# A change to a kernel

A Trainium2 kernel in raw Bass. Each change is traced through the code before it is run; then its result is given, and at the end why.

## The inputs

From the reference program:

~~~python
kernel_name = 'mk_prb_d2_jaxref_r8_e8c3ec'
~~~

The reference program's inputs, by name, type and shape:

~~~text
L0_attn_x: float32 [8, 512, 128]
L0_attn_W_qkv: float32 [384, 128]
L0_attn_W_o: float32 [128, 128]
L0_attn_log_gamma: float32 [16]
L0_ffn_Wqkv: float32 [6, 128, 3072]
L0_ffn_q_scale: float32 [6, 64]
L0_ffn_k_scale: float32 [6, 64]
L0_ffn_Wo: float32 [6, 1024, 128]
L0_ffn_ln_g: float32 [6, 128]
L0_ffn_ln_b: float32 [6, 128]
L0_ffn_W1: float32 [6, 128, 682]
L0_ffn_b1: float32 [6, 682]
L0_ffn_W2: float32 [6, 341, 128]
L0_ffn_b2: float32 [6, 128]
L1_attn_wq_w: float32 [128, 128]
L1_attn_wq_b: float32 [128]
L1_attn_wk_w: float32 [128, 128]
L1_attn_wk_b: float32 [128]
L1_attn_wv_w: float32 [128, 128]
L1_attn_wv_b: float32 [128]
L1_attn_wo_w: float32 [128, 128]
L1_attn_wo_b: float32 [128]
L1_ffn_W_fc: float32 [512, 128]
L1_ffn_ln_w: float32 [512]
L1_ffn_ln_b: float32 [512]
L1_ffn_W_proj: float32 [128, 512]
~~~

## The kernel

This version passes the check below. Parts that the changes do not touch are left out, as marked.

~~~python
import concourse.bass as bass
from concourse import mybir
from contextlib import ExitStack
import numpy as np
FP32 = mybir.dt.float32
BF16 = mybir.dt.bfloat16
F32R = mybir.dt.float32r
ALU = mybir.AluOpType
ACT = mybir.ActivationFunctionType
AX = mybir.AxisListType
D = 128
SEQS = 8
L = 512
TOK = SEQS * L
CH = 512
TILE = 128
TPS = L // TILE
# ... lines 18 to 22 left out
QUADS = HEADS * SLOT // 128
# ... lines 24 to 30 left out
HID = 341
# ... lines 32 to 42 left out
def layernorm_stage(nc, ps, sem, tag, src, dst, ones, eps, src2=None):
    with ExitStack() as c:
# ... lines 45 to 53 left out
        with nc.Block() as block:
            @block.tensor
            def _(pe):
                with pe.Fori(0, SEQS) as i:
                    if src2 is not None:
                        pe.wait_ge(summed, i + 1)
                    nc.tensor.matmul(ps[:, bass.ds(i * CH, CH)], ones[:, :], src(i),
                                     start=True, stop=True).then_inc(mean_done, 1)
                with pe.Fori(0, SEQS) as i:
                    pe.wait_ge(squared, i + 1)
                    nc.tensor.matmul(ps[:, bass.ds(i * CH, CH)], ones[:, :], sq[:, bass.ds(i * CH, CH)],
                                     start=True, stop=True).then_inc(var_done, 1)
            @block.vector
            def _(dve):
# ... lines 68 to 70 left out
                with dve.Fori(0, SEQS) as i:
                    dve.wait_ge(mean_done, i + 1)
                    nc.vector.tensor_tensor(dst(i), src(i), ps[:, bass.ds(i * CH, CH)],
# ... lines 74 to 82 left out
            def _(act):
# ... lines 84 to 86 left out
                with act.Fori(0, SEQS) as i:
                    act.wait_ge(var_done, i + 1)
                    nc.scalar.activation(sd[:, bass.ds(i * CH, CH)], ps[:, bass.ds(i * CH, CH)], ACT.Sqrt,
                                         bias=eps[:, 0:1]).then_inc(std_done, 1)
def retention_stage(nc, ps, sem, w, xn, xr, eps):
    with ExitStack() as c:
        def sb(name, shape, dt=FP32):
            return c.enter_context(nc.sbuf_tensor(f"ret_{name}", shape, dt))
# ... lines 95 to 111 left out
        at = sb("at", [128, 2, TPS, L])
# ... lines 113 to 123 left out
        proj_done = sem("ret_proj_done")
# ... lines 125 to 137 left out
        PQ = [ps[:, 0:CH], ps[:, CH:2 * CH]]
        PS = [ps[:, (2 + j) * CH:(3 + j) * CH] for j in range(TPS)]
        PY = ps[:, 6 * CH:7 * CH]
        PO = ps[:, 7 * CH:8 * CH]
        NQK = 2 * QUADS
        UNITS = NQK + 2 * TPS
        with nc.Block() as block:
# ... lines 145 to 154 left out
            def _(pool):
# ... lines 156 to 160 left out
                with pool.Fori(1, SEQS) as b:
                    pool.wait_ge(proj_done, b * UNITS)
                    nc.gpsimd.tensor_copy(xcur[:, :], xn(b)).then_inc(x_ready, 1)
            @block.tensor
            def _(pe):
# ... lines 166 to 172 left out
                def weigh(b, h):
# ... lines 174 to 176 left out
                    for j in range(TPS):
                        pe.wait_ge(weights_done, (b * HEADS + h) * TPS + (j + 1))
                        last = nc.tensor.matmul(PY[r:r + SLOT, j * TILE:L], vp[:, j, h * SLOT:(h + 1) * SLOT],
                                                at[:, h % 2, j, 0:L - j * TILE],
# ... lines 181 to 183 left out
                with pe.Fori(0, SEQS) as b:
                    pe.wait_ge(x_ready, b + 1)
                    for u in range(UNITS):
                        if u == 0:
                            pe.wait_ge(ksq_done, b * TPS)
                        elif u == 1:
                            pe.wait_ge(v_ready, b * TPS)
                        elif u < NQK + 2:
# ... lines 192 to 194 left out
                        if u < NQK:
                            g = u // 2
                            nc.tensor.matmul(PQ[u % 2], (wq, wk)[u % 2][:, g * 128:(g + 1) * 128], xcur[:, :],
                                             start=True, stop=True).then_inc(proj_done, 1)
                        else:
                            t = (u - NQK) // 2
                            rhs, n = ((wkc, 128), (wv, 512))[u % 2]
                            nc.tensor.matmul(PQ[u % 2][:, 0:n], xcur[:, t * TILE:(t + 1) * TILE], rhs[:, :],
                                             start=True, stop=True).then_inc(proj_done, 1)
# ... lines 204 to 217 left out
            def _(dve):
# ... lines 219 to 239 left out
                with dve.Fori(0, SEQS) as b:
                    for u in range(UNITS):
# ... lines 242 to 247 left out
                        elif u % 2 == 0:
# ... lines 249 to 251 left out
                        else:
                            dve.wait_ge(proj_done, b * UNITS + (u + 1))
# ... lines 254 to 261 left out
                    for h in range(HEADS):
                        for j in range(TPS):
# ... lines 264 to 268 left out
                            nc.vector.tensor_tensor(at[:, h % 2, j, 0:n], PS[j][:, o:o + n], decay[:, h, 0:n],
# ... lines 270 to 273 left out
            def _(act):
# ... lines 275 to 282 left out
                with act.Fori(0, SEQS) as b:
                    for u in range(NQK):
                        act.wait_ge(proj_done, b * UNITS + (u + 1))
                        nc.scalar.activation((qt, kt)[u % 2][:, u // 2, :], PQ[u % 2], ACT.Copy)
                        nc.scalar.activation(rest[:, u, :], PQ[u % 2], ACT.Copy,
                                             scale=split[:, u % 2, 1:2]).then_inc(qk_read, 1)
                    for t in range(TPS):
                        act.wait_ge(proj_done, b * UNITS + (NQK + 2 * t + 1))
# ... lines 291 to 294 left out
                    for g in range(QUADS):
                        act.wait_ge(y_done, b * HEADS + 4 * (g + 1))
                        nc.scalar.activation(yt[:, g, :], PY, ACT.Copy).then_inc(y_read, 1)
def softmax_stage(nc, ps, sem, w, xn, xr, ident):
    with ExitStack() as c:
        def sb(name, shape, dt=FP32):
            return c.enter_context(nc.sbuf_tensor(f"sm_{name}", shape, dt))
# ... lines 302 to 311 left out
        raw = sb("raw", [128, 2 * QUADS, L])
# ... lines 313 to 324 left out
        proj_done = sem("sm_proj_done")
# ... lines 326 to 342 left out
        PQ = [ps[:, 0:CH], ps[:, CH:2 * CH]]
        PS = [ps[:, (2 + j) * CH:(3 + j) * CH] for j in range(TPS)]
        PY = ps[:, 6 * CH:7 * CH]
        PO = ps[:, 7 * CH:8 * CH]
        UNITS = NP + TPS
        with nc.Block() as block:
# ... lines 349 to 356 left out
            def _(pool):
                nc.gpsimd.memset(nmax[:, :, :, :], 0.0).then_inc(nmax_zero, 1)
                nc.gpsimd.tensor_copy(xcur[:, :], xn(0)).then_inc(x_ready, 1)
                with pool.Fori(0, SEQS) as b:
                    for i in range(2 * QUADS):
                        pool.wait_ge(proj_read, b * UNITS + 2 * (i + 1))
                        nc.gpsimd.tensor_tensor(raw[:, i, :], raw[:, i, :], part[:, i, :],
                                                ALU.add).then_inc(rot_ready, 1)
                    pool.wait_ge(proj_done, b * UNITS + UNITS)
# ... lines 366 to 368 left out
            def _(pe):
                def maxima(b, g):
# ... lines 371 to 373 left out
                    elif g == 1:
# ... lines 375 to 418 left out
                with pe.Fori(0, SEQS) as b:
                    pe.wait_ge(x_ready, b + 1)
                    for u in range(UNITS):
                        pe.wait_ge(proj_read, b * UNITS + max(u - 1, 0))
                        if u < NP:
                            g, kind = (u // 2) % QUADS, 2 * (u // (2 * QUADS)) + u % 2
                            nc.tensor.matmul(PQ[u % 2], wp[:, kind, g * 128:(g + 1) * 128], xcur[:, :],
                                             start=True, stop=True).then_inc(proj_done, 1)
                        else:
                            t = u - NP
                            nc.tensor.matmul(PQ[u % 2], xcur[:, t * TILE:(t + 1) * TILE], wv[:, :],
                                             start=True, stop=True).then_inc(proj_done, 1)
# ... lines 431 to 449 left out
            def _(dve):
                dve.wait_ge(loaded, 144)
                dve.wait_ge(nmax_zero, 1)
                with dve.Fori(0, SEQS) as b:
# ... lines 454 to 458 left out
                    for u in range(UNITS):
                        dve.wait_ge(proj_done, b * UNITS + (u + 1))
                        if u < NP:
                            g, kind = (u // 2) % QUADS, 2 * (u // (2 * QUADS)) + u % 2
                            nc.vector.scalar_tensor_tensor((raw, part)[u % 2][:, u // 2, :], PQ[u % 2],
# ... lines 464 to 494 left out
            def _(act):
                act.wait_ge(loaded, 144)
                with act.Fori(0, SEQS) as b:
                    for i in range(2 * QUADS):
                        act.wait_ge(rot_ready, b * 2 * QUADS + (i + 1))
                        nc.scalar.activation(qk[:, i, :], raw[:, i, :], ACT.Copy)
                        nc.scalar.activation(part[:, i, :], raw[:, i, :], ACT.Copy,
                                             scale=split[:, i // QUADS, 1:2]).then_inc(hi_ready, 1)
                    for h in range(HEADS):
# ... lines 504 to 508 left out
                        if h % 4 == 3:
                            g = h // 4
                            act.wait_ge(y_done, b * HEADS + (h + 1))
                            nc.scalar.activation(yt[:, g, :], PY, ACT.Copy).then_inc(y_read, 1)
def transformer_stage(nc, ps, sem, w, xa, xb, ones, eps, ident):
    with ExitStack() as c:
        def sb(name, shape, dt=FP32):
            return c.enter_context(nc.sbuf_tensor(f"tr_{name}", shape, dt))
        NQKV = TPS * SEQS + 1
        UNITS = 8
        QKV0 = 3 * INNER
        wqkv = sb("wqkv", [128, QKV0])
        wo = sb("wo", [128, PAIRS, 128])
        w1 = sb("w1", [128, 2 * HID])
        w2 = sb("w2", [128, HT, 128])
        b1 = sb("b1", [128, 2 * HT])
        b2 = sb("b2", [128, 1])
        lng = sb("lng", [128, 1])
        lnb = sb("lnb", [128, 1])
        qks = sb("qks", [128, 2, DH])
        base = sb("base", [128, 4, TPS, DH])
        rope = sb("rope", [128, 4, TPS, DH])
        identb = sb("identb", [128, 128], BF16)
        mask = sb("mask", [128, 2, PAIRS * 2 * WIN], BF16)
        half = sb("half", [128, 2 * HEADS])
        xs = sb("xs", [128, 2, WIN + TILE])
        va = sb("va", [128, 2, INNER])
        vb = sb("vb", [128, 2, INNER])
        qm = sb("qm", [128, 2, 4, CH])
        raw = sb("raw", [128, 4, CH])
        sqr = sb("sqr", [128, 2, CH])
        ss = sb("ss", [128, 2 * HEADS])
        rn = sb("rn", [128, 2, 2 * HEADS])
        qt = sb("qt", [128, PAIRS, TILE])
        kt = sb("kt", [128, 2, PAIRS, WIN + TILE])
        mx = sb("mx", [128, 2, PAIRS])
        nb = sb("nb", [128, 2, PAIRS])
        pw = sb("pw", [128, HEADS + 1, 2 * WIN])
        rs = sb("rs", [128, HEADS])
        rr = sb("rr", [128, HEADS])
        pt = sb("pt", [128, HEADS, TILE])
        on = sb("on", [128, INNER])
        ot = sb("ot", [128, PAIRS, L])
        xf = sb("xf", [128, TOK])
        hb = sb("hb", [128, 2, HT, CH])
        fsq = ot[:, :, :].rearrange("p a b -> p (a b)")
        fsd = qm[:, :, :, :].rearrange("p a b c -> p (a b c)")
        const_loaded = sem("tr_const_loaded")
        pe_passed = sem("tr_pe_passed")
        dve_passed = sem("tr_dve_passed")
        pool_passed = sem("tr_pool_passed")
        attn_loaded = sem("tr_attn_loaded")
        mlp_loaded = sem("tr_mlp_loaded")
        init_done = sem("tr_init_done")
        scales_done = sem("tr_scales_done")
        xs_ready = sem("tr_xs_ready")
        proj_done = sem("tr_proj_done")
        v_copied = sem("tr_v_copied")
        rot_done = sem("tr_rot_done")
        raw_ready = sem("tr_raw_ready")
        ksq_done = sem("tr_ksq_done")
        qsq_done = sem("tr_qsq_done")
        ss_done = sem("tr_ss_done")
        pool_step = sem("tr_pool_step")
        q_ready = sem("tr_q_ready")
        norms_ready = sem("tr_norms_ready")
        k_ready = sem("tr_k_ready")
        turn_done = sem("tr_turn_done")
        turn_read = sem("tr_turn_read")
        kprev_done = sem("tr_kprev_done")
        scores_done = sem("tr_scores_done")
        max_done = sem("tr_max_done")
        bias_ready = sem("tr_bias_ready")
        exp_done = sem("tr_exp_done")
        again_done = sem("tr_again_done")
        pv_done = sem("tr_pv_done")
        rsum_done = sem("tr_rsum_done")
        on_ready = sem("tr_on_ready")
        wo_done = sem("tr_wo_done")
        xb_ready = sem("tr_xb_ready")
        xf_ready = sem("tr_xf_ready")
        mean_done = sem("tr_mean_done")
        centered = sem("tr_centered")
        squared = sem("tr_squared")
        var_done = sem("tr_var_done")
        std_done = sem("tr_std_done")
        rstd_done = sem("tr_rstd_done")
        normed = sem("tr_normed")
        xn_ready = sem("tr_xn_ready")
        hid_done = sem("tr_hid_done")
        gelu_done = sem("tr_gelu_done")
# ... lines 600 to 606 stand in the diff
        TURNS = 10
        LTURNS = TURNS * TPS * SEQS + 4
        MLPU = 2 * HT
        attn_weights = ((wqkv[:, :], "tr_wqkv"), (wo[:, :, :].rearrange("p a b -> p (a b)"), "tr_wo"))
        mlp_weights = ((w1[:, :], "tr_w1"), (w2[:, :, :].rearrange("p a b -> p (a b)"), "tr_w2"),
                       (b1[:, :], "tr_b1"), (b2[:, :], "tr_b2"), (lng[:, :], "tr_lng"), (lnb[:, :], "tr_lnb"))
        CONST_LOADS = 48
        ATTN_LOADS = 16 * (len(attn_weights) + 1)
        MLP_LOADS = 16 * len(mlp_weights)
        def tile_heads(ap):
            return ap.rearrange("p (h d) -> p h d", d=DH)
        with nc.Block() as block:
            @block.sync
            def _(sp):
                sp.dma_start(base[:, :, :, :], w["c_xpos"]).then_inc(const_loaded, 16)
                sp.dma_start(identb[:, :], w["c_identb"]).then_inc(const_loaded, 16)
                sp.dma_start(mask[:, :, :], w["c_mask"]).then_inc(const_loaded, 16)
                with sp.Fori(0, DEPTH) as l:
                    sp.wait_ge(xb_ready, l * 2 * SEQS)
                    for dst, name in attn_weights:
                        sp.dma_start(dst, w[name][bass.ds(l * 128, 128), :]).then_inc(attn_loaded, 16)
                    sp.dma_start(qks[:, :, :].rearrange("p a b -> p (a b)"),
                                 w["tr_qks"][bass.ds(l * 128, 128), :]).then_inc(attn_loaded, 16)
                    sp.wait_ge(xa_ready, l * SEQS)
                    for dst, name in mlp_weights:
                        sp.dma_start(dst, w[name][bass.ds(l * 128, 128), :]).then_inc(mlp_loaded, 16)
            @block.gpsimd
            def _(pool):
                def square_k(q, i):
                    pool.wait_ge(raw_ready, q * 4 + (i + 1))
                    if i == 0:
                        pool.wait_ge(ss_done, q * 2)
                    nc.gpsimd.tensor_tensor(sqr[:, i, :], raw[:, 2 + i, :], raw[:, 2 + i, :],
                                            ALU.mult).then_inc(ksq_done, 1)
                def inverse_norms(q, par, i):
                    cols = slice(HEADS, 2 * HEADS) if i == 0 else slice(0, HEADS)
                    pool.wait_ge(ss_done, q * 2 + (i + 1))
                    stand_alone(pool, pool_passed)
                    nc.gpsimd.tensor_scalar(ss[:, cols], ss[:, cols], 1e-24, None, ALU.max).then_inc(pool_step, 1)
                    pool.wait_ge(pool_step, q * 5 + (2 + 2 * i))
                    nc.gpsimd.tensor_tensor(rn[:, par, cols], ss[:, cols], half[:, cols],
                                            ALU.pow).then_inc(pool_step, 1)
                    pool.wait_ge(pool_step, q * 5 + (3 + 2 * i))
                def finish(q, par):
                    pool.wait_ge(rot_done, q * 4 + 2)
                    nc.gpsimd.tensor_tensor(qm[:, 0, 2:4, :], qm[:, 0, 2:4, :], qm[:, 1, 2:4, :],
                                            ALU.add).then_inc(pool_step, 1)
                    inverse_norms(q, par, 0)
                    k3 = qm[:, 0, 2:4, :].rearrange("p a (h d) -> p (a h) d", d=DH)
                    nc.gpsimd.tensor_tensor(k3, k3, rn[:, par, HEADS:].unsqueeze(2).broadcast_to([128, HEADS, DH]),
                                            ALU.mult).then_inc(k_ready, 1)
                    pool.wait_ge(rot_done, q * 4 + 4)
                    nc.gpsimd.tensor_tensor(qm[:, 0, 0:2, :], qm[:, 0, 0:2, :], qm[:, 1, 0:2, :],
                                            ALU.add).then_inc(q_ready, 1)
                    inverse_norms(q, par, 1)
                    stand_alone(pool, pool_passed)
                    nc.gpsimd.tensor_scalar(rn[:, par, 0:HEADS], rn[:, par, 0:HEADS], 8.0, None,
                                            ALU.mult).then_inc(norms_ready, 1)
                nc.gpsimd.memset(half[:, :], -0.5).then_inc(init_done, 1)
                nc.gpsimd.memset(kt[:, :, :, :], 0.0).then_inc(init_done, 1)
                pool.wait_ge(init_done, 2)
                with pool.Fori(0, DEPTH) as l:
                    pool.wait_ge(exp_done, l * (HEADS * TPS * SEQS))
                    square_k(l * NQKV, 0)
                    square_k(l * NQKV, 1)
                    finish(l * NQKV, 0)
                    with pool.Fori(0, SEQS) as b:
                        for p in range(TPS):
                            q = l * NQKV + b * TPS + (p + 1)
                            n = (l * SEQS + b) * TPS + p
                            square_k(q, 0)
                            pool.wait_ge(exp_done, n * HEADS + 1)
                            stand_alone(pool, pool_passed)
                            nc.gpsimd.tensor_copy(pw[:, HEADS, :], pw[:, 0, :]).then_inc(again_done, 1)
                            square_k(q, 1)
# ... lines 682 to 699 stand in the diff
                    else:
                        pe.wait_ge(turn_read, base + (k - 1))
                    return PT[k % 2]
                def turn_qk(q, base, first=False):
                    for k in range(4):
                        bank = PT[k % 2] if first and k < 2 else turn(base, k)
                        pe.wait_ge((k_ready, q_ready)[k // 2], q + 1)
                        for i in range(4):
                            last = nc.tensor.transpose(bank[:, i * 128:(i + 1) * 128],
                                                       qm[:, 0, (k + 2) % 4, i * 128:(i + 1) * 128], ident[:, :])
# ... lines 710 to 716 stand in the diff
                            q = l * NQKV + b * TPS + p
                            seq = l * SEQS + b
                            n = seq * TPS + p
                            par = p % 2
                            t0 = l * LTURNS + b * (TPS * TURNS) + (p * TURNS + 4)
                            pe.wait_ge(exp_done, n * HEADS)
                            pe.wait_ge(max_done, n * 2)
                            for e in range(2):
                                nc.tensor.matmul(PS[e], identb[:, :], mask[:, min(p, 1), :], start=True, stop=False,
                                                 skip_group_check=True)
                            pe.wait_ge(turn_read, t0 - 2 if p else t0)
                            pe.wait_ge(kprev_done, q + 1)
                            stand_alone(pe, pe_passed)
                            for hp in range(PAIRS):
                                for e in range(2):
                                    r = slice(64 * e, 64 * e + 64)
                                    for wi in range(WPT):
                                        last = nc.tensor.matmul(
                                            PS[e][wi * WIN:(wi + 1) * WIN, hp * 2 * WIN:(hp + 1) * 2 * WIN],
                                            qt[r, hp, wi * WIN:(wi + 1) * WIN],
# ... lines 737 to 743 stand in the diff
                                if k == 3:
                                    pe.wait_ge(again_done, n + 1)
                                for i in range(4):
                                    h = 4 * k + i
                                    last = nc.tensor.transpose(bank[:, i * 128:(i + 1) * 128],
                                                               pw[:, h:h + 2, :].rearrange("p a b -> p (a b)"),
                                                               ident[:, :])
                                last.then_inc(turn_done, 1)
                            pe.wait_ge(on_ready, n * 2)
                            pe.wait_ge(v_copied, q * 4 + 4)
                            for up in range(2):
                                for hh in range(2):
                                    pe.wait_ge(turn_read, t0 + (4 if up else 2 + 2 * hh))
                                    stand_alone(pe, pe_passed)
                                    for h in range(8 * hh, 8 * hh + 8):
                                        for wi in (2 * up, 2 * up + 1):
                                            r = slice(64 * up, 64 * up + 64)
                                            last = nc.tensor.matmul(
                                                PV[hh][wi * WIN:(wi + 1) * WIN, (h % 8) * DH:(h % 8 + 1) * DH],
                                                pt[r, (h - up) % HEADS, wi * WIN:(wi + 1) * WIN],
                                                (vb, va)[wi % 2][r, par, h * DH:(h + 1) * DH], start=True, stop=True)
                                    if up:
                                        last.then_inc(pv_done, 1)
                            turn_qk(q + 1, t0 + 4)
                            for k in range(2):
                                bank = turn(t0, 8 + k)
                                pe.wait_ge(on_ready, n * 2 + (k + 1))
                                for i in range(4):
                                    a = (4 * k + i) * 128
                                    last = nc.tensor.transpose(bank[:, i * 128:(i + 1) * 128], on[:, a:a + 128],
                                                               ident[:, :])
                                last.then_inc(turn_done, 1)
                        for k in range(2):
                            pe.wait_ge(turn_read, l * LTURNS + b * (TPS * TURNS) + (TPS * TURNS + 4))
                            for hp in range(PAIRS):
                                last = nc.tensor.matmul(PT[k][:, 0:L // 2], wo[:, hp, :],
                                                        ot[:, hp, k * (L // 2):(k + 1) * (L // 2)],
                                                        start=(hp == 0), stop=(hp == PAIRS - 1))
                            last.then_inc(wo_done, 1)
                    with pe.Fori(0, SEQS) as i:
                        pe.wait_ge(xf_ready, l * SEQS + (i + 1))
                        nc.tensor.matmul(ps[:, bass.ds(i * CH, CH)], ones[:, :], xf[:, bass.ds(i * CH, CH)],
                                         start=True, stop=True).then_inc(mean_done, 1)
                    with pe.Fori(0, SEQS) as i:
                        pe.wait_ge(squared, l * SEQS + (i + 1))
                        nc.tensor.matmul(ps[:, bass.ds(i * CH, CH)], ones[:, :], fsq[:, bass.ds(i * CH, CH)],
                                         start=True, stop=True).then_inc(var_done, 1)
                    pe.wait_ge(mlp_loaded, (l + 1) * MLP_LOADS)
                    pe.wait_ge(std_done, (l + 1) * SEQS)
                    stand_alone(pe, pe_passed)
                    with pe.Fori(0, SEQS // 2) as i2:
                        for par in range(2):
                            i = i2 * 2 + par
                            ch = l * SEQS + i
                            pe.wait_ge(xn_ready, ch + 1)
                            for j in range(HT):
                                for kind in range(2):
                                    pe.wait_ge((gelu_done, hid_ready)[kind], ch * HT)
                                    at = (1 - kind) * HID + j * 128
                                    nc.tensor.matmul(ps[0:HW[j], (2 * j + kind) * CH:(2 * j + kind + 1) * CH],
                                                     w1[:, at:at + HW[j]], xf[:, bass.ds(i * CH, CH)],
                                                     start=True, stop=True).then_inc(hid_done, 1)
                            pe.wait_ge(xa_ready, ch - par)
                            for j in range(HT):
                                pe.wait_ge(hid_ready, ch * HT + (j + 1))
                                last = nc.tensor.matmul(PV[par], w2[0:HW[j], j, :], hb[0:HW[j], par, j, :],
                                                        start=(j == 0), stop=(j == HT - 1))
                            last.then_inc(mlp_done, 1)
            @block.vector
            def _(dve):
                def shift(par, b, t):
                    c0 = b * SEQP + (PAD + 1 + t * TILE - WIN)
                    nc.vector.tensor_copy(xs[0:64, par, :], xa[0:64, bass.ds(c0, WIN + TILE)]).then_inc(xs_ready, 1)
                    nc.vector.tensor_copy(xs[64:128, par, :],
                                          xa[64:128, bass.ds(c0 - 1, WIN + TILE)]).then_inc(xs_ready, 1)
# ... lines 819 to 825 stand in the diff
                    src = tile_heads(raw[:, u, :])
                    cos, sin = (rope[:, 2 * (u // 2) + s, p, :].unsqueeze(1) for s in range(2))
                    nc.vector.tensor_tensor(tile_heads(qm[:, 0, u, :]), src, cos.broadcast_to([128, 8, DH]), ALU.mult)
                    rot = tile_heads(qm[:, 1, u, :])
                    h = DH // 2
                    nc.vector.tensor_tensor(rot[:, :, 0:h], src[:, :, h:DH], sin[:, :, 0:h].broadcast_to([128, 8, h]),
                                            ALU.mult)
                    nc.vector.tensor_tensor(rot[:, :, h:DH], src[:, :, 0:h], sin[:, :, h:DH].broadcast_to([128, 8, h]),
                                            ALU.mult).then_inc(rot_done, 1)
                def sum_squares(q, i):
                    cols = slice(HEADS, 2 * HEADS) if i == 0 else slice(0, HEADS)
                    if i == 0:
                        dve.wait_ge(norms_ready, q)
                    dve.wait_ge((ksq_done, qsq_done)[i], q * 2 + 2)
                    nc.vector.tensor_reduce(ss[:, cols], sqr[:, :, :].rearrange("p a (h d) -> p (a h) d", d=DH),
                                            AX.X, ALU.add).then_inc(ss_done, 1)
                def take(q, par, p):
                    rotate(q, p, 0)
                    copy_v(q, par, 0)
                    rotate(q, p, 1)
                    copy_v(q, par, 1)
                    sum_squares(q, 0)
                    rotate(q, p, 2)
                    copy_v(q, par, 2)
                    copy_v(q, par, 3)
                    rotate(q, p, 3)
                dve.wait_ge(const_loaded, CONST_LOADS)
                with dve.Fori(0, DEPTH) as l:
                    dve.wait_ge(attn_loaded, (l + 1) * ATTN_LOADS)
                    h = DH // 2
                    for s in range(2):
                        row = qks[:, s, :].unsqueeze(1)
                        nc.vector.tensor_tensor(rope[:, 2 * s, :, :], base[:, 2 * s, :, :],
                                                row.broadcast_to([128, TPS, DH]), ALU.mult)
                        nc.vector.tensor_tensor(rope[:, 2 * s + 1, :, 0:h], base[:, 2 * s + 1, :, 0:h],
                                                row[:, :, h:DH].broadcast_to([128, TPS, h]), ALU.mult)
                        last = nc.vector.tensor_tensor(rope[:, 2 * s + 1, :, h:DH], base[:, 2 * s + 1, :, h:DH],
                                                       row[:, :, 0:h].broadcast_to([128, TPS, h]), ALU.mult)
                    last.then_inc(scales_done, 1)
                    dve.wait_ge(scales_done, l + 1)
                    dve.wait_ge(xa_ready, l * SEQS)
                    shift(0, 0, 0)
                    take(l * NQKV, 0, 0)
                    sum_squares(l * NQKV, 1)
                    with dve.Fori(0, SEQS) as b:
                        for p in range(TPS):
                            q = l * NQKV + b * TPS + p
                            seq = l * SEQS + b
                            n = seq * TPS + p
                            par = p % 2
                            dve.wait_ge(proj_done, q * UNITS)
                            shift(1 - par, b + (p + 1) // TPS, (p + 1) % TPS)
                            dve.wait_ge(scores_done, n + 1)
                            for e in range(2):
                                nc.vector.tensor_reduce(mx[:, e, :], PS[e].rearrange("p (h j) -> p h j", j=2 * WIN),
                                                        AX.X, ALU.max).then_inc(max_done, 1)
                            dve.wait_ge(max_done, n * 2 + 2)
                            dve.wait_ge(norms_ready, q + 1)
                            nc.vector.scalar_tensor_tensor(
                                nb[:, :, :], mx[:, :, :], -1.0,
                                rn[:, par, 0:HEADS].rearrange("p (h e) -> p e h", e=2), ALU.mult,
                                ALU.mult).then_inc(bias_ready, 1)
                            dve.wait_ge(pv_done, n * 2)
                            take(q + 1, 1 - par, (p + 1) % TPS)
                            dve.wait_ge(exp_done, n * HEADS + HEADS)
                            nc.vector.reciprocal(rr[:, :], rs[:, :]).then_inc(rsum_done, 1)
                            sum_squares(q + 1, 1)
                            dve.wait_ge(rsum_done, n + 1)
                            for hh in range(2):
                                dve.wait_ge(pv_done, n * 2 + (hh + 1))
                                nc.vector.tensor_tensor(
                                    tile_heads(on[:, hh * CH:(hh + 1) * CH]), tile_heads(PV[hh]),
                                    rr[:, hh * 8:(hh + 1) * 8].unsqueeze(2).broadcast_to([128, 8, DH]),
                                    ALU.mult).then_inc(on_ready, 1)
                        for k in range(2):
                            dve.wait_ge(wo_done, (l * SEQS + b) * 2 + (k + 1))
                            cols = bass.ds(b * SEQP + (PAD + 1 + k * (L // 2)), L // 2)
                            nc.vector.tensor_tensor(xb[:, cols], PT[k][:, 0:L // 2], xa[:, cols],
                                                    ALU.add).then_inc(xb_ready, 1)
                    dve.wait_ge(xb_ready, (l + 1) * 2 * SEQS)
                    stand_alone(dve, dve_passed)
                    with dve.Fori(0, SEQS) as i:
                        nc.vector.tensor_copy(xf[0:64, bass.ds(i * CH, CH)], xb[0:64, bass.ds(i * SEQP + (PAD + 1), L)])
                        nc.vector.tensor_copy(xf[64:128, bass.ds(i * CH, CH)],
                                              xb[64:128, bass.ds(i * SEQP + PAD, L)]).then_inc(xf_ready, 1)
                    with dve.Fori(0, SEQS) as i:
                        dve.wait_ge(mean_done, l * SEQS + (i + 1))
                        x = xf[:, bass.ds(i * CH, CH)]
                        nc.vector.tensor_tensor(x, x, ps[:, bass.ds(i * CH, CH)], ALU.subtract).then_inc(centered, 1)
                    with dve.Fori(0, SEQS) as i:
                        dve.wait_ge(std_done, l * SEQS + (i + 1))
                        s = fsd[:, bass.ds(i * CH, CH)]
                        nc.vector.reciprocal(s, s).then_inc(rstd_done, 1)
                    with dve.Fori(0, SEQS) as i:
                        dve.wait_ge(rstd_done, l * SEQS + (i + 1))
                        x = xf[:, bass.ds(i * CH, CH)]
                        nc.vector.tensor_tensor(x, x, fsd[:, bass.ds(i * CH, CH)], ALU.mult).then_inc(normed, 1)
                    with dve.Fori(0, SEQS // 2) as i2:
                        for par in range(2):
                            i = i2 * 2 + par
                            ch = l * SEQS + i
                            for j in range(HT):
                                dve.wait_ge(hid_done, ch * MLPU + (2 * j + 2))
                                dve.wait_ge(gelu_done, ch * HT + (j + 1))
                                o = hb[0:HW[j], par, j, :]
                                nc.vector.scalar_tensor_tensor(o, ps[0:HW[j], (2 * j + 1) * CH:(2 * j + 2) * CH],
                                                               b1[0:HW[j], j:j + 1], o, ALU.add,
                                                               ALU.mult).then_inc(hid_ready, 1)
                            dve.wait_ge(mlp_done, ch + 1)
                            cols = bass.ds(i * SEQP + (PAD + 1), L)
                            nc.vector.scalar_tensor_tensor(xa[:, cols], PV[par], b2[:, 0:1], xb[:, cols], ALU.add,
                                                           ALU.add).then_inc(xa_ready, 1)
            @block.scalar
            def _(act):
                def take_raw(q, i):
                    if i == 0:
# ... lines 942 to 948 stand in the diff
                        act.wait_ge(raw_ready, q * 4 + (i + 3))
                        nc.scalar.activation(sqr[:, i, :], raw[:, i, :], ACT.Square).then_inc(qsq_done, 1)
                def read_qk(par, base):
                    nc.scalar.activation(kt[:, par, :, 0:WIN], kt[:, 1 - par, :, TILE:WIN + TILE],
                                         ACT.Copy).then_inc(kprev_done, 1)
                    for k in range(4):
                        act.wait_ge(turn_done, base + (k + 1))
                        src = PT[k % 2].rearrange("p (i t) -> p i t", t=TILE)
                        o = 4 * (k % 2)
                        dst = kt[:, par, o:o + 4, WIN:WIN + TILE] if k < 2 else qt[:, o:o + 4, :]
                        nc.scalar.activation(dst, src, ACT.Copy).then_inc(turn_read, 1)
                act.wait_ge(init_done, 2)
                with act.Fori(0, DEPTH) as l:
                    for u in range(4):
                        take_raw(l * NQKV, u)
                    square_q(l * NQKV)
                    read_qk(0, l * LTURNS)
                    with act.Fori(0, SEQS) as b:
                        for p in range(TPS):
                            q = l * NQKV + b * TPS + p
                            seq = l * SEQS + b
                            n = seq * TPS + p
                            par = p % 2
                            t0 = l * LTURNS + b * (TPS * TURNS) + (p * TURNS + 4)
                            take_raw(q + 1, 0)
                            act.wait_ge(bias_ready, n + 1)
                            for j in range(4):
                                for hd in range(4 * j, 4 * j + 4):
                                    e, hp = hd % 2, hd // 2
                                    nc.scalar.activation(pw[:, hd, :], PS[e][:, hp * 2 * WIN:(hp + 1) * 2 * WIN],
                                                         ACT.Exp, bias=nb[:, e, hp:hp + 1],
                                                         scale=rn[:, par, hd:hd + 1],
                                                         accum_out=rs[:, hd:hd + 1]).then_inc(exp_done, 1)
                                if j < 3:
                                    take_raw(q + 1, j + 1)
                            for k in range(4):
                                act.wait_ge(turn_done, t0 + (k + 1))
                                nc.scalar.activation(pt[:, 4 * k:4 * k + 4, :],
                                                     PT[k % 2].rearrange("p (i t) -> p i t", t=TILE),
                                                     ACT.Copy).then_inc(turn_read, 1)
                            square_q(q + 1)
                            read_qk(1 - par, t0 + 4)
                            for k in range(2):
                                act.wait_ge(turn_done, t0 + (k + 9))
                                nc.scalar.activation(ot[:, 4 * k:4 * k + 4, p * TILE:(p + 1) * TILE],
                                                     PT[k % 2].rearrange("p (i t) -> p i t", t=TILE),
                                                     ACT.Copy).then_inc(turn_read, 1)
                    with act.Fori(0, SEQS) as i:
                        act.wait_ge(centered, l * SEQS + (i + 1))
                        nc.scalar.activation(fsq[:, bass.ds(i * CH, CH)], xf[:, bass.ds(i * CH, CH)],
                                             ACT.Square).then_inc(squared, 1)
                    with act.Fori(0, SEQS) as i:
                        act.wait_ge(var_done, l * SEQS + (i + 1))
                        nc.scalar.activation(fsd[:, bass.ds(i * CH, CH)], ps[:, bass.ds(i * CH, CH)], ACT.Sqrt,
                                             bias=eps[:, 0:1]).then_inc(std_done, 1)
                    act.wait_ge(mlp_loaded, (l + 1) * MLP_LOADS)
                    with act.Fori(0, SEQS) as i:
                        act.wait_ge(normed, l * SEQS + (i + 1))
                        x = xf[:, bass.ds(i * CH, CH)]
                        nc.scalar.activation(x, x, ACT.Identity, bias=lnb[:, 0:1], scale=lng[:, 0:1]).then_inc(xn_ready, 1)
                    with act.Fori(0, SEQS // 2) as i2:
                        for par in range(2):
                            ch = l * SEQS + (i2 * 2 + par)
                            for j in range(HT):
                                act.wait_ge(hid_done, ch * MLPU + (2 * j + 1))
                                if j == 0:
                                    act.wait_ge(mlp_done, ch - par)
                                nc.scalar.activation(hb[0:HW[j], par, j, :], ps[0:HW[j], 2 * j * CH:(2 * j + 1) * CH],
                                                     ACT.Gelu, bias=b1[0:HW[j], HT + j:HT + j + 1]).then_inc(gelu_done, 1)
def mlp_stage(nc, ps, sem, w, xn, xr, xcat, ones4, eps):
    with ExitStack() as c:
        def sb(name, shape, dt=FP32):
            return c.enter_context(nc.sbuf_tensor(f"ml_{name}", shape, dt))
        wf = sb("wf", [128, MLP])
        wp = sb("wp", [128, MT, 128])
        neg = sb("neg", [128, MLP])
        lnw = sb("lnw", [128, MT])
        lnb = sb("lnb", [128, MT])
        asum = sb("asum", [128, 2])
        ga = sb("ga", [128, 4])
# ... lines 1029 to 1050 left out
        def bank(k):
            return ps[:, k * CH:(k + 1) * CH]
# ... lines 1053 to 1150 left out
def program(nc, w, out):
    ctx = ExitStack()
    with ctx:
        def sem(name):
            return ctx.enter_context(nc.semaphore(name))
        def sb(name, shape, dt=FP32):
            return ctx.enter_context(nc.sbuf_tensor(name, shape, dt))
# ... lines 1158 to 1164 left out
        ps = ctx.enter_context(nc.psum_tensor("ps", [128, 8 * CH], FP32))
# ... lines 1166 to 1185 left out
        layernorm_stage(nc, ps, sem, "a", plain, padded(xa), ones, eps)
        retention_stage(nc, ps, sem, w, padded(xa), plain, eps)
        transformer_stage(nc, ps, sem, w, xa, xb, ones, eps, ident)
        layernorm_stage(nc, ps, sem, "b", plain, padded(xb), ones, eps, src2=padded(xa))
        softmax_stage(nc, ps, sem, w, padded(xb), plain, ident)
        mlp_stage(nc, ps, sem, w, padded(xb), plain, out, ones4, eps)
# ... lines 1192 to 1297 left out
~~~

## The check

Each version is built for the chip and then run in the instruction-level simulator with its race detector on. The run must end, and the outputs must be finite and agree with the reference within bounds. A version can fail by a data race, a semaphore race, a deadlock, NaN or inf, wrong values, a read of memory that it has not written, or a refusal by the build. The simulator fills memory that was never written with NaN and refuses most reads of bytes that still belong to an earlier tile.

## Change 1, to the kernel above

~~~diff
--- before.py
+++ after.py
@@ -600,7 +600,7 @@
         hid_ready = sem("tr_hid_ready")
         mlp_done = sem("tr_mlp_done")
         xa_ready = sem("tr_xa_ready")
-        P2 = [ps[:, 0:CH], ps[:, CH:2 * CH]]
+        PK = [ps[:, 0:CH], ps[:, CH:2 * CH]]
         PT = [ps[:, 2 * CH:3 * CH], ps[:, 3 * CH:4 * CH]]
         PS = [ps[:, 4 * CH:5 * CH], ps[:, 5 * CH:6 * CH]]
         PV = [ps[:, 6 * CH:7 * CH], ps[:, 7 * CH:8 * CH]]
@@ -682,18 +682,21 @@
                             finish(q, (p + 1) % 2)
             @block.tensor
             def _(pe):
-                def project(q, par):
+                def project(q, par, outputs):
                     pe.wait_ge(xs_ready, q * 2 + 2)
                     for u in range(UNITS):
+                        i = u % 2
                         if u == 0:
-                            pe.wait_ge(v_copied, q * 4)
-                        elif u in (2, 3, 6, 7):
-                            pe.wait_ge(raw_ready, q * 4 + (u - 1 if u < 4 else u - 3))
-                        elif u >= 4:
-                            pe.wait_ge(v_copied, q * 4 + (u - 3))
+                            pe.wait_ge(raw_ready, q * 4)
+                        elif u == 2:
+                            pe.wait_ge(on_ready, outputs)
+                        elif 4 <= u < 6:
+                            pe.wait_ge(raw_ready, q * 4 + (i + 1))
+                        elif u >= 6:
+                            pe.wait_ge(v_copied, q * 4 + (i + 1))
                         lhs = xs[:, par, 0:TILE] if u >= 6 else xs[:, par, WIN:WIN + TILE]
                         at = (1, 2, 0, 2)[u // 2] * INNER + (u % 2) * CH
-                        nc.tensor.matmul(P2[u % 2], lhs, wqkv[:, at:at + CH], start=True, stop=True).then_inc(proj_done, 1)
+                        nc.tensor.matmul((PK, PV)[u // 2 % 2][i], lhs, wqkv[:, at:at + CH], start=True, stop=True).then_inc(proj_done, 1)
                 def turn(base, k, after_wo=False):
                     if after_wo is not False:
                         pe.wait_ge(xb_ready, after_wo)
@@ -710,7 +713,7 @@
                         last.then_inc(turn_done, 1)
                 with pe.Fori(0, DEPTH) as l:
                     pe.wait_ge(attn_loaded, (l + 1) * ATTN_LOADS)
-                    project(l * NQKV, 0)
+                    project(l * NQKV, 0, l * (2 * TPS * SEQS))
                     turn_qk(l * NQKV, l * LTURNS, first=True)
                     with pe.Fori(0, SEQS) as b:
                         for p in range(TPS):
@@ -737,7 +740,7 @@
                                             kt[r, par, hp, wi * WIN:(wi + 2) * WIN],
                                             start=False, stop=(hp == PAIRS - 1), skip_group_check=True)
                             last.then_inc(scores_done, 1)
-                            project(q + 1, 1 - par)
+                            project(q + 1, 1 - par, n * 2)
                             for k in range(4):
                                 bank = turn(t0, k, seq * 2 if p == 0 and k < 2 else False)
                                 pe.wait_ge(exp_done, n * HEADS + min(4 * (k + 1) + 1, HEADS))
@@ -819,7 +822,7 @@
                 def copy_v(q, par, i):
                     dve.wait_ge(proj_done, q * UNITS + (3, 4, 7, 8)[i])
                     nc.vector.tensor_copy((va, vb)[i // 2][:, par, (i % 2) * CH:(i % 2 + 1) * CH],
-                                          P2[i % 2]).then_inc(v_copied, 1)
+                                          PV[i % 2]).then_inc(v_copied, 1)
                 def rotate(q, p, i):
                     u = (2, 3, 0, 1)[i]
                     dve.wait_ge(raw_ready, q * 4 + (i + 1))
@@ -942,7 +945,7 @@
                         act.wait_ge(rot_done, q * 4)
                         act.wait_ge(ksq_done, q * 2)
                     act.wait_ge(proj_done, q * UNITS + (1, 2, 5, 6)[i])
-                    nc.scalar.activation(raw[:, (2, 3, 0, 1)[i], :], P2[i % 2], ACT.Copy).then_inc(raw_ready, 1)
+                    nc.scalar.activation(raw[:, (2, 3, 0, 1)[i], :], PK[i % 2], ACT.Copy).then_inc(raw_ready, 1)
                 def square_q(q):
                     act.wait_ge(ss_done, q * 2 + 1)
                     for i in range(2):
~~~

### Trace

1. The diff, hunk by hunk:
   - `P2` (banks 0, 1) is renamed `PK`; `PV` stays on banks 6, 7.
   - `project` takes `outputs`. Its waits change: u=0 on `raw_ready`, u=2 on `on_ready`, u=4,5 on `raw_ready`, u=6,7 on `v_copied`. Its output becomes `(PK, PV)[u // 2 % 2][i]`.
   - The head call passes `l * (2 * TPS * SEQS)`.
   - The in-loop call passes `n * 2`.
   - `copy_v` reads `PV[i % 2]`.
   - `take_raw` reads `PK[i % 2]`.

2. Unit-to-bank map. u//2%2 is 0 for u=0,1,4,5, giving `PK` banks 0,1. It is 1 for u=2,3,6,7, giving `PV` banks 6,7. `copy_v` waits for `proj_done` at 3,4,7,8, which are units 2,3,6,7, and reads banks 6,7,6,7. `take_raw` waits at 1,2,5,6, which are units 0,1,4,5, and reads banks 0,1,0,1. Reader and writer banks agree. Each output is [128, 512] fp32, 2 KiB, exactly one bank. DVE and ACT may read PSUM, so the operands are legal. No use of `P2` is visible after the change.

3. `PK` reuse. Can u=0 overwrite bank 0 before ACT has read it? u=0 waits `raw_ready >= q*4`, meaning all four raw copies of the previous projection. u=1 follows on the same in-order queue under that same wait. u=4 waits `q*4+1` and u=5 waits `q*4+2`, the copies of units 0 and 1. For q=0 the first value is 0, which is right. Banks 0,1 are closed within the tile loop by these counts.

4. `PV` reuse at the start of a projection. u=2 of `project(q + 1, 1 - par, n * 2)` waits `on_ready >= 2n`. DVE increments `on_ready` twice a tile, after reading `PV[hh]`, so 2n covers tiles 0..n-1. At n=0 it is 0, and the only earlier users are project(0)'s v units. Are those copied? `project(1)` at n=0 has u=2 with `on_ready >= 0`, and u=0 waits `raw_ready >= 4`. However, scores of tile 0 precede it: `kprev_done` and `turn_read` come from ACT's `read_qk(0, ...)`, after `square_q(0)`, which waits `ss_done >= 1`. That `ss_done` is incremented by `sum_squares(0, 0)`, which sits after `copy_v` 0 and 1 but before `copy_v` 2 and 3 in `take`. `turn_qk` also waits `q_ready >= 1`, and Pool gives that after `rot_done >= 4`. `rotate(.,.,3)` is behind both v copies on DVE's queue. The Trainium skill states the DVE queue is strict FIFO, so project(0)'s copies precede project(1)'s v units.

5. Head of a later layer, l=1. `project(33, 0, 64)` waits `on_ready >= 64` at u=2, which is all 32 tiles times 2. Before that, `xs_ready >= 68` stands behind DVE's `dve.wait_ge(xa_ready, l * SEQS)` = 8, so the MLP's reads of `PV[par]` and of banks 0 to 5 are past. This case closes.

6. Within one projection, u=6 overwrites unit 2 in bank 6 and waits `v_copied >= (q')*4+1`; u=7 waits `+2`, with q' the projected index. These are the copies of units 2 and 3, so this is covered. Once u=7 is issued, PE knows `v_copied >= q'*4+2` and nothing more.

7. What overwrites units 6 and 7 in banks 6,7? In tile n, `project(q + 1, ...)` runs before the attention product `nc.tensor.matmul(PV[hh][...], ..., start=True, stop=True)`. That product's guards are `pe.wait_ge(on_ready, n * 2)`, `pe.wait_ge(v_copied, q * 4 + 4)` and `turn_read`. The second names q, not q+1. With n=0, q=0 it asks for 4, while the copies of project(1)'s units 6 and 7 are `v_copied` 7 and 8. PE has already passed 6 at u=7, so this wait adds nothing. Question: does something else order copies 7 and 8 before the product?

8. Paths from DVE to PE between u=7 and the product, at n=0:
   - Turns wait `exp_done` 5, 9, 13, 16. ACT's exps wait `bias_ready >= 1`, issued by DVE before `take(q + 1, ...)`.
   - Between exps, `take_raw(1, 1..3)` waits `proj_done` and, at i=0, `rot_done`/`ksq_done` counts of the previous index; it names no `v_copied`. `raw_ready` for i=3 needs only unit 5.
   - `again_done >= 1` comes from Pool after `square_k(1, 0)` (`raw_ready >= 5`, `ss_done >= 2`) and `exp_done >= 1`. DVE's `ss_done` 2 belongs to q=0.
   - `turn_read` t0+2 and t0+4 come from ACT after those exps.
   - `xb_ready >= 0` at n=0 is trivial.

   None of these follows `copy_v(1, 1, 2)` or `copy_v(1, 1, 3)`, which stand behind `sum_squares(1, 0)` and `rotate(1, 1, 2)` on DVE.

9. So PE's write to bank 6 (and 7) and DVE's `tensor_copy` out of that bank are unordered. The transposes in between usually give DVE time, but elapsed time is no ordering. The Trainium skill's PSUM page says a TensorE write and a VectorE read in one bank and quadrant must be guarded by semaphore by bank. Before the change, the v units lived in banks 0,1, so `q * 4 + 4` was needed only for `va`/`vb`. Middle tile n=17 in layer 0: the wait is 72, copies of q+1=18 end at 76, PE knows 74. Same gap. The last tile n=31 projects the spare q=32 and has the gap too.

10. Deadlock check. u=2 at tile n waits for tile n-1's normalisation. DVE does that after `pv_done` of n-1, already issued by PE, and after `take(q)`, whose projection is complete. u=6 and u=7 wait on `copy_v` 0 and 1, which need `raw_ready` from ACT; ACT needs `bias_ready`, and DVE issues that from scores already sent. There is no cycle.

11. Weighing. The bank map, `PK` guards, layer boundary and liveness hold. The fault is the attention product overwriting banks 6,7 while the next tile's units 6 and 7 may still be waiting for `copy_v`. It first exists in tile 0 of layer 0, and a happens-before detector should report it. If an overwrite really happened, wrong values would follow, but the unordered pair comes first. The forecast is a data race.

Verdict before the run: it fails with a data race (chance of passing: 6 in 100).

### Result

The version failed with a data race.

~~~text
PsumBankConflict: PSUM bank conflict (core 0): PE WRITE(ps) and the earlier DVE READ(ps) both use PSUM bank 6, partitions 0-31, and nothing orders them: the earlier instruction is DVE instruction #764 and engine PE is only synchronized with DVE instructions through #759.
Prior Instruction I-3382 : DVE TensorCopy wait:S[tr_proj_done]>=R[DVE_tmp_3379] out=[dt.float32@tr_vb_set+1024:[[2048, 128], [1, 512]]] in=[dt.float32@ps_set+3072:[[4096, 128], [1, 512]]]  update:S[tr_v_copied]++1
Current Instruction I-2104 :  PE Matmult out=[dt.float32@ps_set+3072:[[4096, 32], [1, 64]]] in=[dt.float32@tr_vb_set:[[2048, 64], [1, 64]], dt.float32@tr_pt_set:[[2048, 64], [1, 32]]] start_tensor_calc=True stop_tensor_calc=True tile_size=(64, 32) tile_position=(0, 0) 
~~~

## Trying a fix

Steps 7 to 9 found it: DVE #764 (I-3382, reading `ps`+3072 into `tr_vb`+1024) is `copy_v(1, 1, 2)`; I-2104 is tile 0's first product in bank 6. PE knows DVE only through #759. The product must wait for all four copies of q+1, `q * 4 + 8`.

~~~diff
--- before.py
+++ after.py
@@ -754,5 +754,5 @@
                                 last.then_inc(turn_done, 1)
                             pe.wait_ge(on_ready, n * 2)
-                            pe.wait_ge(v_copied, q * 4 + 4)
+                            pe.wait_ge(v_copied, q * 4 + 8)
                             for up in range(2):
                                 for hh in range(2):
~~~

At tile 0 the product now waits for 8, so units 6 and 7 have left banks 6 and 7; the same count covers every tile and the spare projection. The new risk is a deadlock, but `take(q + 1, ...)` up to its last copy needs only `pv_done` of earlier tiles, `raw_ready`, `norms_ready` and `ksq_done`, none of which follows this product. A second, hidden conflict at a layer boundary remains possible, though the printed waits order those bank uses. Chance of passing: 91 in 100.

The patched version passed the check.

The run confirms the cure on the simulator; the patched version was not run on a chip. The patch holds bank 6's products until the copy out of bank 7 has finished too, slightly more order than that bank needs. The forecast's "needs only" omits `proj_done`, which `copy_v` also waits for; that projection precedes the product, so no deadlock follows. No other printed place needs mending.

## Why change 1 failed

The rule comes from the Trainium skill's PSUM page: accesses by two engines to one bank and quadrant must be ordered by semaphore.

In the passing kernel units 6 and 7 lived in `P2`, banks 0 and 1, apart from `PV`, so the old wait had only to guard the product's SBUF operands.

A chip would be harmed if DVE fell behind: the copy would read overwritten or colliding data. How often that would happen is not known.

The trace in hindsight. The forecast was right. Steps 7 and 8 decided it, and the bound in step 6 agrees with the message: in `take`, `copy_v` 2 comes five DVE instructions after `copy_v` 1, as #764 comes after #759. Step 9's numbers also recount. Its remark that the transposes "usually give DVE time" is a guess, though the finding does not rest on it. The result settles the doubt about bank 6; bank 7 has the same gap by the code, but the message does not name it. The patched version passed, so no second fault was hidden behind the first in this check.

To carry over. When projection outputs move into PSUM banks that a later matmul of the same tile overwrites, recount that matmul's wait against the newest projection's last read of the bank that the matmul overwrites. A wait that formerly guarded only the SBUF operands may name an index one projection too old.
